# A change to a kernel

A Trainium2 kernel in raw Bass. Each change is traced through the code before it is run; then its result is given, and at the end why.

## The inputs

From the reference program:

~~~python
kernel_name = 'mk_decoder_postln_d2_seqx_r4_55ddc0'
~~~

The reference program's inputs, by name, type and shape:

~~~text
x: float32 [2, 1024, 256]
ctx_1024: float32 [2, 64, 256]
fside_BxSxS2_0: float32 [2, 1024, 64]
L0_attn_w_in: float32 [768, 256]
L0_attn_b_in: float32 [768]
L0_attn_conv_w: float32 [768, 3]
L0_attn_conv_b: float32 [768]
L0_attn_w1: float32 [64, 33]
L0_attn_b1: float32 [64]
L0_attn_w2: float32 [512, 64]
L0_attn_b2: float32 [512]
L0_attn_filt_bias: float32 [2, 256]
L0_attn_filt_decay: float32 [2, 256]
L0_attn_w_out: float32 [256, 256]
L0_attn_b_out: float32 [256]
L0_xattn_Wq: float32 [256, 256]
L0_xattn_bq: float32 [256]
L0_xattn_Wk: float32 [256, 256]
L0_xattn_bk: float32 [256]
L0_ffn_slot_init: float32 [64, 256]
L0_ffn_w1: float32 [512, 128]
L0_ffn_b1: float32 [128]
L0_ffn_w2: float32 [128, 64]
L0_ffn_b2: float32 [64]
L0_ffn_tau: float32 [1]
L0_ffn_Wih: float32 [768, 256]
L0_ffn_Whh: float32 [768, 256]
L0_ffn_bih: float32 [768]
L0_ffn_bhh: float32 [768]
L0_ffn_wq: float32 [256, 64]
L0_ffn_bq: float32 [64]
L0_ffn_wk: float32 [256, 64]
L0_ffn_bk: float32 [64]
L0_ffn_wv: float32 [256, 256]
L0_ffn_bv: float32 [256]
L0_ffn_ln_g: float32 [256]
L0_ffn_ln_b: float32 [256]
L0_ffn_wvp: float32 [256, 256]
L0_ffn_bvp: float32 [256]
L0_ffn_wo: float32 [256, 256]
L0_ffn_bo: float32 [256]
L1_attn_in_proj_w: float32 [768, 256]
L1_attn_in_proj_b: float32 [768]
L1_attn_out_proj_w: float32 [256, 256]
L1_attn_out_proj_b: float32 [256]
L1_xattn_Wq: float32 [256, 256]
L1_xattn_bq: float32 [256]
L1_xattn_Wk: float32 [256, 256]
L1_xattn_bk: float32 [256]
L1_xattn_Wv: float32 [256, 256]
L1_xattn_bv: float32 [256]
L1_xattn_beta_risk: float32 []
L1_xattn_beta_prio: float32 []
L1_xattn_beta_impl: float32 []
L1_ffn_gate_weight: float32 [32, 256]
L1_ffn_e_score_correction_bias: float32 [32]
L1_ffn_experts_gate_up: float32 [32, 256, 256]
L1_ffn_experts_down: float32 [32, 256, 128]
L1_ffn_shared_gate_w: float32 [256, 256]
L1_ffn_shared_up_w: float32 [256, 256]
L1_ffn_shared_down_w: float32 [256, 256]
~~~

## The kernel

This version passes the check below. Parts that the changes do not touch are left out, as marked.

~~~python
from contextlib import ExitStack
import math
import numpy as np
import concourse.bass as bass
from concourse import mybir
F32 = mybir.dt.float32
F32R = mybir.dt.float32r
ALU = mybir.AluOpType
ACT = mybir.ActivationFunctionType
AX = mybir.AxisListType
B, L, D = 2, 1024, 256
TOK = B * L
P = 128
TILES = TOK // P
UNITS = TILES // 2
GROUPS = TILES // 4
KD = D // P
BANK = 512
BLOCKS = L // P
# ... lines 20 to 25 left out
ALL_E = EXPERTS + SHARED
# ... lines 27 to 48 left out
    def chain(self, ins):
        self.mark(ins)
        self.wait()
# ... lines 52 to 85 left out
def cross_weights(nc, d, m, scope, layer):
# ... lines 87 to 95 left out
    sb = lambda n, shape: scope.enter_context(nc.sbuf_tensor(f"x{layer}_{n}", shape, F32))
# ... lines 97 to 138 left out
def slot_weights(nc, d, m, scope):
    R = B * SLOTS
# ... lines 141 to 168 left out
def load_table(a, m, function):
    at = m.tables_loaded = m.tables_loaded + 1
    a.activation(m.unread[:, at:at + 1], m.eps[:, 0:1], function)
def norm_state(nc, m, scope, tag):
    s = Record()
    s.st = scope.enter_context(nc.sbuf_tensor(f"{tag}_st", [P, 2, 2, 6], F32))
    s.mv = scope.enter_context(nc.sbuf_tensor(f"{tag}_mv", [P, UNITS, 2, 2], F32))
    s.std = scope.enter_context(nc.sbuf_tensor(f"{tag}_std", [P, UNITS, 2], F32))
    s.rstd = scope.enter_context(nc.sbuf_tensor(f"{tag}_rstd", [P, UNITS, 2], F32))
    s.shift = scope.enter_context(nc.sbuf_tensor(f"{tag}_shift", [P, UNITS, 2], F32))
    s.out_done, s.summed, s.stats, s.root, s.scaled, s.normed_first, s.normed_second, s.turned, s.xt_done = (
        new_semaphore(nc, m, f"{tag}_{n}") for n in
        ("out_done", "summed", "stats", "root", "scaled", "normed_first", "normed_second", "turned", "xt_done"))
    return s
def norm_sum(v, dve, m, s, u, bank, first=lambda: None):
    x = m.X[:, 2 * u:2 * u + 2, :]
    if bank is not None:
        v.wait_ge(s.out_done, u + 1)
        first()
        v.tensor_tensor(x, m.PS[:, bank, :].rearrange("p (i d) -> p i d", i=2), x, ALU.add).then_inc(s.summed, 1)
        v.wait_ge(s.summed, u + 1)
    for i in range(2):
        dve.mark(v.bn_stats(s.st[:, u % 2, i, :], m.X[:, 2 * u + i, :]))
    dve.wait()
    for i in range(2):
        v.bn_aggr(s.mv[:, u, i, :], s.st[:, u % 2, i, :]).then_inc(s.stats, 1)
def norm_root(a, m, s, u):
    a.wait_ge(s.stats, 2 * u + 2)
    a.activation(s.std[:, u, :], s.mv[:, u, :, 1], ACT.Sqrt, bias=m.eps[:, 0:1]).then_inc(s.root, 1)
def norm_scale(v, dve, s, u):
    v.wait_ge(s.root, u + 1)
    dve.chain(v.reciprocal(s.rstd[:, u, :], s.std[:, u, :]))
    v.scalar_tensor_tensor(s.shift[:, u, :], s.mv[:, u, :, 0], -1.0, s.rstd[:, u, :],
                           ALU.mult, ALU.mult).then_inc(s.scaled, 1)
def norm_first(v, m, s, u):
    v.wait_ge(s.scaled, u + 1)
    x = m.X[:, 2 * u, :]
    v.tensor_scalar(x, x, s.rstd[:, u, 0:1], s.shift[:, u, 0:1], ALU.mult, ALU.add).then_inc(s.normed_first, 1)
def norm_second(a, m, s, u):
    a.wait_ge(s.scaled, u + 1)
    x = m.X[:, 2 * u + 1, :]
    a.activation(x, x, ACT.Identity, bias=s.shift[:, u, 1:2], scale=s.rstd[:, u, 1:2]).then_inc(s.normed_second, 1)
def wait_normed(eng, s, units):
    eng.wait_ge(s.normed_first, units)
    eng.wait_ge(s.normed_second, units)
# ... lines 214 to 239 left out
def convolution_state(nc, m, scope):
    cv = Record()
    sb = lambda n, shape: scope.enter_context(nc.sbuf_tensor(f"cv_{n}", shape, F32))
# ... lines 243 to 328 left out
def hyena_prepare(nc, d, m):
# ... lines 330 to 336 left out
    with ExitStack() as scope:
        sem = lambda n: new_semaphore(nc, m, f"pj_{n}")
        sb = lambda n, shape: scope.enter_context(nc.sbuf_tensor(f"pj_{n}", shape, F32))
        W, padded, taps = sb("w", [P, KD, 3 * D]), sb("padded", [P, 2, B, L + 2]), sb("taps", [P, 2, B, L])
        pe, w1, w2 = sb("pe", [EMB, L]), sb("w1", [EMB, 64]), sb("w2", [65, 2 * D])
        negt, rate, shift = sb("negt", [P, BLOCKS]), sb("rate", [P, 2 * D]), sb("shift", [P, 2 * D])
# ... lines 343 to 356 left out
        with nc.Block(no_gpsimd_drain=True) as block:
            @block.sync
            def _(sp):
# ... lines 360 to 367 left out
                sp.dma_start(shift[:, :], rows_of(d["hy_fbias"])).then_inc(out_loaded, 16)
# ... lines 369 to 372 left out
            def _(pool):
# ... lines 374 to 379 left out
                pool.tensor_tensor(H[:, :, :], H[:, :, :], shift[:, :].unsqueeze(1).to_broadcast([P, BLOCKS, 2 * D]),
# ... lines 381 to 431 left out
            def _(a):
                def decays(first):
                    for i in range(first, first + 4):
# ... lines 435 to 521 left out
def hyena_convolve(nc, d, m):
# ... lines 523 to 534 left out
    with ExitStack() as scope:
        sem = lambda n: new_semaphore(nc, m, f"cv_{n}")
        sb = lambda n, shape: scope.enter_context(nc.sbuf_tensor(f"cv_{n}", shape, F32))
# ... lines 538 to 542 left out
        kept, products, joined, inverses, held, sums, combined, started, scaled, pool_added, added, pool_updated = (
            sem(n) for n in ("kept", "products", "joined", "inverses", "held", "sums", "combined", "started", "scaled",
                             "pool_added", "added", "pool_updated"))
        def combine(eng, k, which):
            eng.wait_ge(sums, 8 * (k + 1))
            if k:
                eng.wait_ge(added, PER_ORDER * (k // 2) + len(SECONDS) * (k % 2))
                eng.wait_ge(started, len(FIRSTS) * ((k + 1) // 2))
                if k > 1:
                    eng.wait_ge(scaled, 4 * (k // 2))
# ... lines 553 to 561 left out
        with nc.Block(no_gpsimd_drain=True) as block:
# ... lines 563 to 608 left out
            def _(a):
# ... lines 610 to 625 left out
                def scale_last(o):
                    a.wait_ge(combined, 16 * o + 16)
                    for n, (block_, g, factor) in enumerate(theirs(FIRSTS) + theirs(SECONDS)):
                        a.activation(T[:, 0, n, :], G[g], ACT.Copy, scale=factor(1)).then_inc(scaled, 1)
# ... lines 630 to 636 left out
                for o in range(ORDERS):
                    if o:
                        a.wait_ge(scaled, 4 * o)
# ... lines 640 to 648 left out
            def _(pool):
# ... lines 650 to 664 left out
                for o in range(ORDERS):
# ... lines 666 to 679 left out
                    for n in range(4):
                        block_ = Y[:, POOL_UPDATES[n % 2], :]
                        pool.wait_ge(scaled, 4 * o + n + 1)
# ... lines 683 to 754 left out
def hyena_out(nc, d, m):
    banks = (4, 5)
    with ExitStack() as scope:
# ... lines 758 to 762 left out
        with nc.Block(no_gpsimd_drain=True) as block:
# ... lines 764 to 812 left out
            def _(a):
                for u in range(UNITS + 3):
# ... lines 815 to 821 left out
                    if 2 <= u <= UNITS + 1:
                        norm_second(a, m, s, u - 2)
# ... lines 824 to 830 left out
            def _(v):
                dve = Steps(v, step)
                for u in range(UNITS + 1):
                    if u < UNITS:
                        v.wait_ge(biased, u + 1)
                        norm_sum(v, dve, m, s, u, u % 4)
                    if u >= 1:
                        norm_scale(v, dve, s, u - 1)
                        norm_first(v, m, s, u - 1)
def cross_attend(nc, d, m, layer):
# ... lines 841 to 843 left out
    with ExitStack() as scope:
        sem = lambda n: new_semaphore(nc, m, f"{tag}_{n}")
        sb = lambda n, shape: scope.enter_context(nc.sbuf_tensor(f"{tag}_{n}", shape, F32))
# ... lines 847 to 859 left out
        with nc.Block(no_gpsimd_drain=True) as block:
# ... lines 861 to 938 left out
            def _(a):
# ... lines 940 to 945 left out
                load_table(a, m, ACT.Sqrt)
                for g in range(GROUPS + 2):
# ... lines 948 to 956 left out
                    if 1 <= g <= GROUPS:
                        for u in (2 * g - 2, 2 * g - 1):
                            norm_root(a, m, s, u)
                        for u in (2 * g - 2, 2 * g - 1):
                            norm_second(a, m, s, u)
# ... lines 962 to 966 left out
            def _(v):
# ... lines 968 to 974 left out
                def shift(g):
# ... lines 976 to 987 left out
                def weigh(g):
# ... lines 989 to 991 left out
                    dve.chain(v.reciprocal(den[:, g, :], den[:, g, :]))
                    v.tensor_tensor(W[:, 4 * g:4 * g + 4, b * KEYS:(b + 1) * KEYS], sg,
                                    den[:, g, :].unsqueeze(2).to_broadcast([P, 4, KEYS]), ALU.mult).then_inc(weighted, 1)
                for g in range(GROUPS):
                    shift(g)
# ... lines 997 to 999 left out
                for g in range(GROUPS):
                    for u in (2 * g, 2 * g + 1):
                        norm_sum(v, dve, m, s, u, 3 + u % 3)
                    if g + 2 < GROUPS:
                        weigh(g + 2)
                    for u in (2 * g, 2 * g + 1):
                        norm_scale(v, dve, s, u)
                    for u in (2 * g, 2 * g + 1):
                        norm_first(v, m, s, u)
# ... lines 1009 to 1015 left out
def slot_route(nc, d, m):
    with ExitStack() as scope:
        sem = lambda n: new_semaphore(nc, m, f"sr_{n}")
        sb = lambda n, shape: scope.enter_context(nc.sbuf_tensor(f"sr_{n}", shape, F32))
# ... lines 1020 to 1028 left out
        with nc.Block(no_gpsimd_drain=True) as block:
# ... lines 1030 to 1036 left out
            def _(t):
# ... lines 1038 to 1060 left out
                def collect(g):
# ... lines 1062 to 1069 left out
                    for i in range(4 * g, 4 * g + 4):
                        first, last = i == 0, i == TILES - 1
                        t.matmul(m.PS[:, 6, 0:D], m.AL[:, i, :], m.X[:, i, :], start=first, stop=last)
                        t.matmul(m.PS[:, 7, 0:1], m.AL[:, i, :], m.ones[:, 0:1], start=first, stop=last)
# ... lines 1074 to 1081 left out
            def _(a):
# ... lines 1083 to 1089 left out
                load_table(a, m, ACT.Gelu)
# ... lines 1091 to 1104 left out
            def _(v):
# ... lines 1106 to 1111 left out
                v.reciprocal(tau[:, :], tau[:, :]).then_inc(tau_step, 1)
                v.wait_ge(tau_step, 3)
                def pick(g):
# ... lines 1115 to 1131 left out
                    dve.chain(v.reciprocal(den[:, q, :], den[:, q, :]))
# ... lines 1133 to 1139 left out
def slot_update(nc, d, m):
    R = B * SLOTS
    with ExitStack() as scope:
        sem = lambda n: new_semaphore(nc, m, f"su_{n}")
        sb = lambda n, shape: scope.enter_context(nc.sbuf_tensor(f"su_{n}", shape, F32))
# ... lines 1145 to 1150 left out
        AB, ABT, y, st, mv, std = sb("ab", [P, R]), sb("abT", [P, R]), sb("y", [P, D]), sb("st", [P, 6]), sb("mv", [P, 2]), sb("std", [P, 1])
        yT, sv, svT = sb("yT", [P, KD, R]), sb("sv", [P, D]), sb("svT", [P, KD, R])
        step, zeroed, bo_added = sem("step"), sem("zeroed"), sem("bo_added")
        names = ("si", "si_turned", "siT", "gates", "rz_in", "rz", "cell_in", "cell", "new", "new_turned", "newT", "qkv",
                 "qk", "val", "scores", "top", "exps", "ab", "ab_turned", "abT", "comm", "stats", "root", "y",
                 "y_turned", "yT", "values", "sv", "sv_turned", "svT", "out")
        made = {n: sem(n) for n in names}
        with nc.Block(no_gpsimd_drain=True) as block:
# ... lines 1159 to 1217 left out
            def _(a):
# ... lines 1219 to 1226 left out
                load_table(a, m, ACT.Exp)
# ... lines 1228 to 1236 left out
                a.activation(std[:, :], mv[:, 1:2], ACT.Sqrt, bias=m.eps[:, 0:1]).then_inc(made["root"], 1)
# ... lines 1238 to 1240 left out
            def _(v):
# ... lines 1242 to 1244 left out
                dve.chain(v.reciprocal(den[:, :], den[:, :]))
# ... lines 1246 to 1266 left out
                dve.chain(v.reciprocal(sm[:, :], sm[:, :]))
# ... lines 1268 to 1274 left out
                v.bn_aggr(mv[:, :], st[:, :]).then_inc(made["stats"], 1)
                v.wait_ge(made["root"], 1)
                dve.chain(v.reciprocal(std[:, :], std[:, :]))
                v.wait_ge(made["stats"], 1)
                dve.chain(v.tensor_scalar(y[:, :], y[:, :], mv[:, 0:1], std[:, 0:1], ALU.subtract, ALU.mult))
# ... lines 1280 to 1313 left out
def norm_scalar_step(a, m, s, u, banks):
    if u < UNITS:
        norm_root(a, m, s, u)
    if 1 <= u <= UNITS:
        norm_second(a, m, s, u - 1)
# ... lines 1319 to 1323 left out
def norm_vector_side(v, dve, m, s):
    for u in range(UNITS + 1):
        if u < UNITS:
            norm_sum(v, dve, m, s, u, u % 4)
        if u >= 1:
            norm_scale(v, dve, s, u - 1)
            norm_first(v, m, s, u - 1)
def axis_attend(nc, d, m):
    J = TILES // B
    with ExitStack() as outer:
        OT = outer.enter_context(nc.sbuf_tensor("OT", [P, KD, TOK], F32))
        with ExitStack() as scope:
            sem = lambda n: new_semaphore(nc, m, f"aa_{n}")
            sb = lambda n, shape: scope.enter_context(nc.sbuf_tensor(f"aa_{n}", shape, F32))
# ... lines 1338 to 1346 left out
            with nc.Block(no_gpsimd_drain=True) as block:
# ... lines 1348 to 1412 left out
                def _(v):
# ... lines 1414 to 1434 left out
                    def weigh(j):
# ... lines 1436 to 1438 left out
                        dve.chain(v.reciprocal(den[:, q, :, :], den[:, q, :, :]))
# ... lines 1440 to 1458 left out
def axis_out(nc, d, m, OT):
    banks = (4, 5)
    with ExitStack() as scope:
# ... lines 1462 to 1466 left out
        with nc.Block(no_gpsimd_drain=True) as block:
# ... lines 1468 to 1502 left out
                        copy_folded(a, m, 7)
            @block.vector
            def _(v):
                dve = Steps(v, step)
                for u in range(UNITS + 1):
                    if u < UNITS:
                        v.wait_ge(biased, u + 1)
                        norm_sum(v, dve, m, s, u, u % 4)
                    if u >= 1:
                        norm_scale(v, dve, s, u - 1)
                        norm_first(v, m, s, u - 1)
def expert_weights(nc, m, mem):
    sb = lambda n, shape, dt=F32: mem.enter_context(nc.sbuf_tensor(n, shape, dt))
    m.XS = [sb(f"XT_{z}", [P, KD, TOK], F32R) for z in ("high", "low")]
    m.GU, m.DN = [sb(f"gu{h}", [P, KD, 2 * P]) for h in range(2)], [sb(f"dn{h}", [P, D]) for h in range(2)]
    m.GUS = [[sb(f"gu{h}{z}", [P, KD, 2 * P], F32R) for z in ("high", "low")] for h in range(2)]
    m.DNS = [[sb(f"dn{h}{z}", [P, D], F32R) for z in ("high", "low")] for h in range(2)]
    m.gate, m.score = sb("gate", [P, KD, EXPERTS]), sb("score", [P, TILES, EXPERTS])
    m.w_loaded, m.w_high, m.w_split = ([new_semaphore(nc, m, f"w_{n}{h}") for h in range(2)] for n in ("loaded", "high", "split"))
    m.gate_loaded, m.logits, m.x_high, m.x_low, m.scored = (
        new_semaphore(nc, m, n) for n in ("gate_loaded", "logits", "x_high", "x_low", "scored"))
def load_expert(sp, d, m, it, h):
    sp.dma_start(m.GU[h][:, :, :], d["guT"][2 * it + h].rearrange("(k p) n -> p k n", p=P)).then_inc(m.w_loaded[h], 16)
    sp.dma_start(m.DN[h][:, :], d["dnT"][2 * it + h]).then_inc(m.w_loaded[h], 16)
def weights_high(a, m, it, h):
    a.wait_ge(m.w_loaded[h], it * 32 + 32)
    for dst, src in ((m.GUS[h][0], m.GU[h]), (m.DNS[h][0], m.DN[h])):
        a.activation(dst[:], src[:], ACT.Copy).then_inc(m.w_high[h], 1)
def weights_low(pool, m, it, h):
    pool.wait_ge(m.w_high[h], 2 * it + 2)
    for dst, src in ((m.GUS[h], m.GU[h]), (m.DNS[h], m.DN[h])):
        pool.tensor_tensor(dst[1][:], src[:], dst[0][:].bitcast(F32), ALU.subtract).then_inc(m.w_split[h], 1)
def x_high(a, m, g):
    part = slice(g * BANK, (g + 1) * BANK)
    a.activation(m.XS[0][:, :, part], m.XT[:, :, part], ACT.Copy).then_inc(m.x_high, 1)
def x_low(pool, m, g):
    part = slice(g * BANK, (g + 1) * BANK)
    pool.wait_ge(m.x_high, g + 1)
    pool.tensor_tensor(m.XS[1][:, :, part], m.XT[:, :, part], m.XS[0][:, :, part].bitcast(F32),
                       ALU.subtract).then_inc(m.x_low, 1)
def gate_logits(t, m, g, bank):
    for i in range(4 * g, 4 * g + 4):
        for k in range(KD):
            ins = t.matmul(m.PS[:, bank, i * EXPERTS:(i + 1) * EXPERTS], m.XT[:, k, i * P:(i + 1) * P], m.gate[:, k, :],
                           start=k == 0, stop=k == KD - 1)
    ins.then_inc(m.logits, 1)
def experts(nc, d, m):
    ROUNDS = ALL_E // 2
    UPR = 2 * GROUPS
    GS = EXPERTS // GROUPS_E
    PARTS = ((0, 0), (0, 1), (1, 0))
    out = d["out"].rearrange("(i p) d -> p i d", p=P)
    with ExitStack() as scope:
        sem = lambda n: new_semaphore(nc, m, f"ex_{n}")
        sb = lambda n, shape, dt=F32: scope.enter_context(nc.sbuf_tensor(f"ex_{n}", shape, dt))
        C = sb("c", [P, TILES, EXPERTS])
        SI, H = sb("si", [P, 2, BANK]), sb("h", [P, 2, BANK])
        HS = [sb(f"h{z}", [P, 2, BANK], F32R) for z in ("high", "low")]
        ebias, biased_score = sb("ebias", [P, EXPERTS]), sb("biased", [P, TILES, EXPERTS])
        group, group_rest, group_top = sb("group", [P, TILES, 12]), sb("group_rest", [P, TILES, 12]), sb("group_top", [P, TILES, 8])
        masked, rest, top, den = sb("masked", [P, TILES, EXPERTS + 2]), sb("rest", [P, TILES, EXPERTS + 2]), sb("top", [P, TILES, 8]), sb("den", [P, TILES])
        s = norm_state(nc, m, scope, "ln")
        gu_done, silu_done, prod_done, high_done, h_done, down_done, acc_done = (
            sem(n) for n in ("gu", "silu", "prod", "high", "h", "down", "acc"))
        loaded, step, stored = sem("loaded"), sem("step"), sem("stored")
        with nc.Block(no_gpsimd_drain=True) as block:
            @block.sync
            def _(sp):
                sp.dma_start(ebias[:, :], rows_of(d["e_bias"])).then_inc(loaded, 16)
                with sp.Fori(1, ROUNDS) as it:
                    for h in range(2):
                        sp.wait_ge(m.w_split[h], 2 * it)
                        load_expert(sp, d, m, it, h)
                for u in range(0, UNITS, 2):
                    wait_normed(sp, s, u + 2)
                    sp.dma_start(out[:, 2 * u:2 * u + 4, :], m.X[:, 2 * u:2 * u + 4, :]).then_inc(stored, 16)
                sp.wait_ge(stored, 16 * UNITS // 2)
            @block.gpsimd
            def _(pool):
                x_low(pool, m, GROUPS - 1)
# ... lines 1583 to 1588 stand in the diff
                    h, g = divmod(u, GROUPS)
                    if g == 0:
                        t.wait_ge(m.w_split[h], 2 * it + 2)
                    if not first:
                        t.wait_ge(prod_done, it * UPR + (u - 1))
                    for part in range(2):
                        for k in range(KD):
                            for n, (w, x) in enumerate(PARTS):
                                ins = t.matmul(m.PS[:, 2 * part + u % 2, :], m.GUS[h][w][:, k, part * P:(part + 1) * P],
                                               m.XS[x][:, k, g * BANK:(g + 1) * BANK],
                                               start=k == 0 and n == 0, stop=k == KD - 1 and n == 2)
                    ins.then_inc(gu_done, 1)
                def down(it, u):
                    h = u // GROUPS
                    n = it * UPR + u
                    t.wait_ge(h_done, n + 1)
                    t.wait_ge(acc_done, n + 1)
                    for i in range(4):
                        for z, (a_, w) in enumerate(PARTS):
                            ins = t.matmul(m.PS[:, 4 + 2 * (u % 2) + i // 2, (i % 2) * D:(i % 2 + 1) * D],
                                           HS[a_][:, u % 2, i * P:(i + 1) * P], m.DNS[h][w][:, :], start=z == 0, stop=z == 2)
                    ins.then_inc(down_done, 1)
                def unit(it, u, ahead=True):
                    if u + 2 < UPR:
                        gate_up(it, u + 2)
                    elif ahead:
                        gate_up(it + 1, u + 2 - UPR)
                    down(it, u)
                t.wait_ge(m.x_low, GROUPS - 1)
                gate_up(0, 0, first=True)
                gate_up(0, 1, first=True)
                t.wait_ge(m.x_low, GROUPS)
                with t.Fori(0, ROUNDS - 1) as it:
                    for u in range(UPR):
                        unit(it, u)
                for u in range(UPR):
                    unit(ROUNDS - 1, u, ahead=False)
            @block.scalar
            def _(a):
                def silu(it, u):
                    a.wait_ge(gu_done, it * UPR + (u + 1))
                    a.activation(SI[:, u % 2, :], m.PS[:, u % 2, :], ACT.Silu).then_inc(silu_done, 1)
                def high(it, u):
                    a.wait_ge(prod_done, it * UPR + (u + 1))
                    a.activation(HS[0][:, u % 2, :], H[:, u % 2, :], ACT.Copy).then_inc(high_done, 1)
                def next_weights(it, h):
                    a.wait_ge(down_done, it * UPR - (UPR - GROUPS * (h + 1)))
                    weights_high(a, m, it, h)
                def turn(it, first=False, last=False):
                    for u in range(UPR):
                        if u + 1 < UPR:
# ... lines 1640 to 1647 stand in the diff
                        if u == GROUPS and not last:
                            next_weights(it + 1, 0)
                silu(0, 0)
                turn(0, first=True)
# ... lines 1652 to 1662 stand in the diff
                def product(it, u):
                    v.wait_ge(silu_done, it * UPR + (u + 1))
                    v.tensor_tensor(H[:, u % 2, :], m.PS[:, 2 + u % 2, :], SI[:, u % 2, :], ALU.mult).then_inc(prod_done, 1)
                def low(it, u):
                    v.wait_ge(high_done, it * UPR + (u + 1))
                    v.tensor_tensor(HS[1][:, u % 2, :], H[:, u % 2, :], HS[0][:, u % 2, :].bitcast(F32),
                                    ALU.subtract).then_inc(h_done, 1)
                def accumulate(it, u, half, shared=False):
                    h, g = divmod(u, GROUPS)
                    if half == 0:
                        v.wait_ge(down_done, it * UPR + (u + 1))
                    for i in (2 * half, 2 * half + 1):
                        x = m.X[:, 4 * g + i, :]
                        y = m.PS[:, 4 + 2 * (u % 2) + i // 2, (i % 2) * D:(i % 2 + 1) * D]
                        if shared:
                            ins = v.tensor_tensor(x, y, x, ALU.add)
                        else:
                            ins = v.scalar_tensor_tensor(x, y, C[:, 4 * g + i, bass.ds(it * 2 + (h - SHARED), 1)], x,
                                                         ALU.mult, ALU.add)
                    if half == 1:
                        ins.then_inc(acc_done, 1)
                def unit(it, u, shared=False, last=False):
                    nxt = (it, u + 1) if u + 1 < UPR else (it + 1, 0)
                    more = u + 1 < UPR or not last
                    if more:
                        product(*nxt)
                    accumulate(it, u, 0, shared)
                    if more:
                        low(*nxt)
                    accumulate(it, u, 1, shared)
                grouped = lambda x: x.rearrange("p i (g e) -> p i g e", g=GROUPS_E)
                def route(n):
                    if n == 0:
                        dve.chain(v.tensor_tensor(biased_score[:, :, :], m.score[:, :, :],
                                                  ebias[:, :].unsqueeze(1).to_broadcast([P, TILES, EXPERTS]), ALU.add))
                        dve.chain(v.tensor_reduce(group[:, :, 0:GROUPS_E], grouped(biased_score[:, :, :]), AX.X, ALU.max))
                        for i in range(TILES):
                            dve.mark(v.max(group_top[:, i, :], group[:, i, 0:GROUPS_E]))
                        dve.wait()
                    elif n == 1:
                        dve.chain(v.memset(group_top[:, :, TOP_GROUPS:8], LOW))
                        for i in range(TILES):
                            dve.mark(v.match_replace(group_rest[:, i, :], group_top[:, i, :], group[:, i, :], HIGH))
                        dve.wait()
                    elif n == 2:
                        dve.chain(v.tensor_tensor(group_rest[:, :, :], group_rest[:, :, :], group[:, :, :], ALU.not_equal))
                        dve.chain(v.tensor_tensor(grouped(masked[:, :, 0:EXPERTS]), grouped(biased_score[:, :, :]),
                                                  group_rest[:, :, 0:GROUPS_E].unsqueeze(3).to_broadcast([P, TILES, GROUPS_E, GS]),
                                                  ALU.mult))
                        dve.chain(v.tensor_scalar(masked[:, :, 0:EXPERTS], masked[:, :, 0:EXPERTS], 0.0, None, ALU.add))
                    elif n == 3:
                        for i in range(TILES):
                            dve.mark(v.max(top[:, i, :], masked[:, i, 0:EXPERTS]))
                        dve.wait()
                    elif n == 4:
                        dve.chain(v.memset(top[:, :, TOP_E:8], LOW))
                        for i in range(TILES):
                            dve.mark(v.match_replace(rest[:, i, :], top[:, i, :], masked[:, i, :], HIGH))
                        dve.wait()
                    elif n == 5:
                        dve.chain(v.tensor_tensor(rest[:, :, 0:EXPERTS], rest[:, :, 0:EXPERTS], masked[:, :, 0:EXPERTS], ALU.not_equal))
                        dve.chain(v.tensor_tensor(m.score[:, :, :], m.score[:, :, :], rest[:, :, 0:EXPERTS], ALU.mult))
                        dve.chain(v.tensor_reduce(den[:, :], m.score[:, :, :], AX.X, ALU.add))
                    elif n == 6:
                        dve.chain(v.tensor_scalar(den[:, :], den[:, :], 1e-20, None, ALU.add))
                        dve.chain(v.reciprocal(den[:, :], den[:, :]))
# ... lines 1729 to 1734 stand in the diff
                product(0, 0)
                low(0, 0)
                v.wait_ge(loaded, 16)
                for u in range(UPR):
                    unit(0, u, shared=True)
                    route(u)
                with v.Fori(1, ROUNDS - 1) as it:
                    for u in range(UPR):
# ... lines 1743 to 1757 stand in the diff
        m.semaphores = []
        sb = lambda n, shape: mem.enter_context(nc.sbuf_tensor(n, shape, F32))
        m.X, m.XT = sb("X", [P, TILES, D]), sb("XT", [P, KD, TOK])
        m.ident, m.cols, m.eps, m.ones = sb("ident", [P, P]), sb("cols", [P, NCOLS]), sb("eps", [P, 1]), sb("ones", [P, P])
        m.unread, m.tables_loaded = sb("unread", [P, 8]), -1
        m.PS = mem.enter_context(nc.psum_tensor("PS", [P, 8, BANK], F32))
        m.FW, m.IV = sb("FW", [P, CLASSES, 3, P]), sb("IV", [P, CLASSES, 3, P])
        with ExitStack() as hyena:
            m.transforms_loaded = new_semaphore(nc, m, "transforms_loaded")
            m.x_loaded = [new_semaphore(nc, m, f"x_loaded{g}") for g in range(GROUPS)]
            m.V = hyena.enter_context(nc.sbuf_tensor("V", [P, 3, BLOCKS, B * D], F32))
            m.H = m.X[:, :, :].rearrange("p i d -> p (i d)").rearrange("p (a n) -> p a n", n=BANK)
            hyena_out_weights(nc, d, m, hyena)
            with ExitStack() as convolution:
                m.cv = convolution_state(nc, m, convolution)
                hyena_prepare(nc, d, m)
                hyena_convolve(nc, d, m)
            cross_weights(nc, d, m, hyena, 0)
            hyena_out(nc, d, m)
            slot_weights(nc, d, m, hyena)
            cross_attend(nc, d, m, 0)
            axis_weights(nc, d, m)
            slot_mixer(nc, d, m)
        end_layer(nc, m)
        cross_weights(nc, d, m, mem, 1)
        axis_attend(nc, d, m)
        expert_weights(nc, m, mem)
        cross_attend(nc, d, m, 1)
        experts(nc, d, m)
def constants():
    f4 = np.float32
    t = np.arange(L, dtype=f4) / f4(L - 1)
    bands = np.arange(EMB, dtype=f4)
    arg = ((t[:, None] * bands[None, :]).astype(f4) * f4(FREQ)).astype(f4)
    peT = np.sin(arg.astype(np.float64)).astype(f4).T
    negt = -t.reshape(BLOCKS, P).T
    p, r, c = np.arange(P)[:, None, None], np.arange(P)[None, None, :], np.arange(CLASSES)[None, :, None]
    turn = (p * (2 * (c + 16 * r) + 1)) % (4 * L) * (np.pi / (2 * L))
    forward = np.stack([np.cos(turn), np.sin(turn), -np.sin(turn)], axis=2)
    inverse = np.ascontiguousarray(forward.transpose(3, 1, 2, 0)) / (L * L)
    return {"peT": peT, "negt": negt, "forward": forward, "inverse": inverse, "ident": np.eye(P)}
def expert_gates(g):
    own = g["L1_ffn_experts_gate_up"].transpose(0, 2, 1)
    gate, up = (g[f"L1_ffn_shared_{n}_w"].reshape(SHARED, P, D) for n in ("gate", "up"))
    return np.concatenate([np.concatenate([gate, up], axis=1).transpose(0, 2, 1), own])
def expert_downs(g):
    own = g["L1_ffn_experts_down"].transpose(0, 2, 1)
    return np.concatenate([g["L1_ffn_shared_down_w"].T.reshape(SHARED, P, D), own])
def kernel(**inputs):
    import concourse.bacc as bacc
    from concourse.bass_utils import run_bass_kernel_spmd
    g = {k: np.asarray(v) for k, v in inputs.items()}
    cols = np.zeros((P, NCOLS), np.float32)
    for name, source in (("b_in", "L0_attn_b_in"), ("conv_b", "L0_attn_conv_b"), ("hy_b1", "L0_attn_b1"),
                         ("x0_bq", "L0_xattn_bq"), ("x0_bk", "L0_xattn_bk"), ("f_b1", "L0_ffn_b1"),
                         ("f_bq", "L0_ffn_bq"), ("f_bk", "L0_ffn_bk"), ("x1_bq", "L1_xattn_bq"), ("x1_bk", "L1_xattn_bk")):
        at, n = COLS[name]
        part = g[source].reshape(n, -1).T
        cols[:part.shape[0], at:at + n] = part
    at, n = COLS["conv_w"]
    cols[:, at:at + n] = g["L0_attn_conv_w"].reshape(6, P, 3).transpose(1, 0, 2).reshape(P, 18)
    x = g["x"].reshape(TOK, D)
    arrays = {
        "x": x, "xT": x.T, "cols": cols,
        "hy_w_inT": g["L0_attn_w_in"].T, "hy_w1T": g["L0_attn_w1"].T, "hy_w2T": g["L0_attn_w2"].T,
        "hy_b2": g["L0_attn_b2"], "hy_decay": g["L0_attn_filt_decay"].reshape(-1),
        "hy_fbias": g["L0_attn_filt_bias"].reshape(-1), "hy_w_outT": g["L0_attn_w_out"].T, "hy_b_out": g["L0_attn_b_out"],
        "ctx": g["ctx_1024"].reshape(B * KEYS, D), "ctxT": g["ctx_1024"].reshape(B * KEYS, D).T,
        "wkT0": g["L0_xattn_Wk"].T, "wq0": g["L0_xattn_Wq"], "wkT1": g["L1_xattn_Wk"].T, "wq1": g["L1_xattn_Wq"],
        "wvT": g["L1_xattn_Wv"].T, "bv": g["L1_xattn_bv"], "table": g["fside_BxSxS2_0"].reshape(TOK, KEYS),
        "betas": np.stack([g[f"L1_xattn_beta_{n}"].reshape(()) for n in ("risk", "prio", "impl")]),
        "slots2": np.tile(g["L0_ffn_slot_init"], (B, 1)), "slotsT2": np.tile(g["L0_ffn_slot_init"], (B, 1)).T,
        "f_wihT": g["L0_ffn_Wih"].T, "f_whhT": g["L0_ffn_Whh"].T,
        **{f"f_{n}": g[f"L0_ffn_{n}"] for n in ("w1", "w2", "b2", "tau", "bih", "bhh", "wq", "wk", "wv", "bv",
                                                "ln_g", "ln_b", "wvp", "bvp", "wo", "bo")},
        "a_inT": g["L1_attn_in_proj_w"].T, "a_in_b": g["L1_attn_in_proj_b"],
        "a_outT": g["L1_attn_out_proj_w"].T, "a_out_b": g["L1_attn_out_proj_b"],
        "gateT": g["L1_ffn_gate_weight"].T, "e_bias": g["L1_ffn_e_score_correction_bias"],
        "guT": expert_gates(g), "dnT": expert_downs(g),
        **constants(),
# ... lines 1838 to 1847 left out
~~~

## The check

Each version is built for the chip and then run in the instruction-level simulator with its race detector on. The run must end, and the outputs must be finite and agree with the reference within bounds. A version can fail by a data race, a semaphore race, a deadlock, NaN or inf, wrong values, a read of memory that it has not written, or a refusal by the build. The simulator fills memory that was never written with NaN and refuses most reads of bytes that still belong to an earlier tile.

## Change 1, to the kernel above

~~~diff
--- before.py
+++ after.py
@@ -1583,6 +1583,8 @@
                 with pool.Fori(1, ROUNDS) as it:
                     for h in range(2):
                         weights_low(pool, m, it, h)
+                for u in range(UNITS - 2):
+                    norm_first(pool, m, s, u)
             @block.tensor
             def _(t):
                 def gate_up(it, u, first=False):
@@ -1640,8 +1642,6 @@
                             silu(it, u + 1)
                         elif not last:
                             silu(it + 1, 0)
-                        else:
-                            load_table(a, m, ACT.Sqrt)
                         high(it, u)
                         if u == 0 and not first:
                             next_weights(it, 1)
@@ -1652,11 +1652,11 @@
                 with a.Fori(1, ROUNDS - 1) as it:
                     turn(it)
                 turn(ROUNDS - 1, last=True)
-                for u in range(UNITS + 1):
-                    if u < UNITS:
+                for units in (range(UNITS - 2), range(UNITS - 2, UNITS)):
+                    for u in units:
                         norm_root(a, m, s, u)
-                    if u >= 1:
-                        norm_second(a, m, s, u - 1)
+                    for u in units:
+                        norm_second(a, m, s, u)
             @block.vector
             def _(v):
                 dve = Steps(v, step)
@@ -1729,6 +1729,15 @@
                         dve.chain(v.tensor_scalar(den[:, :], den[:, :], 2.5, None, ALU.mult))
                         dve.chain(v.tensor_tensor(C[:, :, :], m.score[:, :, :],
                                                   den[:, :].unsqueeze(2).to_broadcast([P, TILES, EXPERTS]), ALU.mult))
+                def norm_group(g):
+                    v.wait_ge(acc_done, ROUNDS * UPR - GROUPS + g + 3)
+                    for u in (2 * g, 2 * g + 1):
+                        norm_sum(v, dve, m, s, u, None)
+                def scale_units(first, end):
+                    v.wait_ge(s.root, end)
+                    dve.chain(v.reciprocal(s.rstd[:, first:end, :], s.std[:, first:end, :]))
+                    v.scalar_tensor_tensor(s.shift[:, first:end, :], s.mv[:, first:end, :, 0], -1.0, s.rstd[:, first:end, :],
+                                           ALU.mult, ALU.mult).then_inc(s.scaled, end - first)
                 v.sem_inc(acc_done, 2)
                 dve.mark(v.memset(group[:, :, GROUPS_E:12], LOW))
                 dve.mark(v.memset(masked[:, :, EXPERTS:EXPERTS + 2], LOW))
@@ -1743,15 +1752,16 @@
                         unit(it, u)
                 for u in range(UPR):
                     unit(ROUNDS - 1, u, last=True)
-                    if u >= GROUPS:
-                        g = u - GROUPS
-                        v.wait_ge(acc_done, ROUNDS * UPR - UPR + u + 3)
-                        for n in (2 * g, 2 * g + 1):
-                            norm_sum(v, dve, m, s, n, None)
-                    if u >= UPR - 2:
-                        for n in range(0, UNITS - 2) if u == UPR - 2 else (UNITS - 2, UNITS - 1):
-                            norm_scale(v, dve, s, n)
-                            norm_first(v, m, s, n)
+                    if u == UPR - 2:
+                        for g in range(GROUPS - 1):
+                            norm_group(g)
+                    if u == UPR - 1:
+                        norm_group(GROUPS - 1)
+                scale_units(0, UNITS - 2)
+                scale_units(UNITS - 2, UNITS)
+                v.wait_ge(s.normed_first, UNITS - 2)
+                for u in (UNITS - 2, UNITS - 1):
+                    norm_first(v, m, s, u)
 def build(nc, d):
     with ExitStack() as mem:
         m = Record()
~~~

### Trace

1. The diff by hunk.
   - Pool: after the `weights_low` loop, `norm_first(pool, m, s, u)` for u = 0..5. This touches `m.X` tiles 0,2,..,10, `s.rstd`, `s.shift`, and the semaphores `s.scaled` (wait) and `s.normed_first` (increment).
   - Scalar, `turn`: the `else: load_table(a, m, ACT.Sqrt)` branch is gone (one column of `m.unread`).
   - Scalar, tail: roots for units 0..5, seconds for 0..5, then roots 6,7 and seconds 6,7.
   - Vector: new helpers `norm_group(g)` (`acc_done`, `s.stats`, `s.st`, `s.mv`) and `scale_units(first, end)` (`s.root`, `s.rstd`, `s.shift`, and `s.scaled` raised by `end - first`).
   - Vector, tail: statistics for groups 0..2 after unit 6 and for group 3 after unit 7, then two scalings, a wait on `normed_first`, and `norm_first` for 6 and 7.

2. Sizes. TILES = 16, UNITS = 8, GROUPS = 4, UPR = 8. Write R for ROUNDS. `UNITS - 2` is 6. Unit u of the norm covers tiles 2u and 2u+1. Group g covers tiles 4g..4g+3, so it is norm units 2g and 2g+1.

3. Can the `acc_done` waits be met? `v.sem_inc(acc_done, 2)` starts it at 2 and each unit adds 1. After `unit(R-1, 6)` the count is 2 + 8(R-1) + 7 = 8R + 1. `norm_group(0)` waits for 8R - 4 + 0 + 3 = 8R - 1, group 1 for 8R, group 2 for 8R + 1. All can be met by increments already issued. Group 3, after unit 7, waits for 8R + 2, the final total. The accumulates with h = 1 run at u = 4..7 with g = 0..3, so group g is final at u = 4+g, whose increment makes 8(R-1)+4+g+1+2 = 8R - 1 + g. Each wait names exactly its group's last add.

4. Do units 6 and 7 of the round stall because the statistics moved? The tensor engine's `down(R-1, 7)` waits for `h_done` and for `acc_done` of 8(R-1)+8 = 8R. Product and low for 7 are issued inside `unit(R-1, 6)`, before the statistics, and `acc_done` is 8R + 1 after it. Nothing there needs the statistics.

5. The statistics buffer `s.st` has two slots, and six units now run back to back. Unit 2 writes `s.st[:, 0]`, which `bn_aggr` of unit 0 reads. Between them stand the two `bn_stats` of unit 1, marked, and `dve.wait()`. VectorE is a strict FIFO queue by the Trainium skill's TensorE page ("ScalarE/VectorE/GpSimdE: 8 strict FIFO"), and the wait covers instructions later than that `bn_aggr`. The same spacing holds for units 3, 4 and 5. The read precedes the overwrite.

6. Scalar tail against vector tail, by hand. `s.stats` gains 2 per unit: 12 after group 2, 16 after group 3.
   - Scalar roots 0..5 wait for 2,4,..,12 and raise `s.root` to 6. Then `norm_second(a, m, s, 0)` waits for `scaled` 1.
   - Vector finishes unit 7 and group 3. Does this need the scalar engine? Unit 7 needs `silu` 7 and `high` 7, both issued inside `turn(R-1, last=True)`, ahead of the roots. Group 3 needs only `acc_done`.
   - `scale_units(0, 6)` waits for root 6, which is met, and raises `scaled` by 6. Scalar seconds 0..5 wait for 1..6, all met. Scalar then roots 6 and 7 on stats 14 and 16, giving root 8.
   - `scale_units(6, 8)` waits for root 8 and raises `scaled` to 8. Seconds 6 and 7 go.
   - Pool's six firsts wait for `scaled` 1..6 and raise `normed_first` to 6. Vector's wait for 6 is then met and it adds 7 and 8.
   There is no cycle.

7. Are the batched operands written? `s.std[:, 0:6, :]` comes from six activations, each counted in `s.root`. `s.mv[:, 0:6, :, 0]` comes from `bn_aggr` on the same engine; the scalar engine waited on `s.stats` of 12 before the sixth root, so the root wait carries that completion too. For 6:8 the figures are 16 and 8. `rstd` is read by `scalar_tensor_tensor` after `dve.chain`, which waits for the reciprocal. Shapes agree at [P, 6, 2] and [P, 2, 2]. The ranges 0:6 and 6:8 are disjoint, so the second scaling does not overwrite what Pool or Scalar may still be reading from the first.

8. Does Pool touch X too early? `norm_first` waits `s.scaled` ≥ u+1, and the first raise is 6, on completion of an instruction that follows the `acc_done` waits and the `bn_stats` reads of groups 0..2. The raise also follows `rstd` through the chain. Pool writes tiles 0,2,..,10, Scalar writes 1,3,..,15, Vector writes 12 and 14, so no two engines write one tile. The GPSIMD warning about cores concerns partitions written by another core; each Pool instruction here updates its own partitions in place and takes scalars from VectorE output behind a semaphore.

9. `s.normed_first` now has two incrementing engines. Could a wait be met by the wrong one? Sync waits for 2, 4, 6 and 8. Vector increments only after `v.wait_ge(s.normed_first, UNITS - 2)`, when Pool's six are complete. So 2, 4 and 6 can only be Pool's, and 8 needs all. Pool's instruction k+1 cannot complete before k, because each core takes its own share in order and completion needs all eight. The count is unambiguous. Sync's last store needs `normed_first` 8, which also covers Pool's work despite `no_gpsimd_drain=True`.

10. Legality of Pool's `tensor_scalar`. All operands (`m.X`, `rstd`, `shift`) are SBUF fp32, so the PSUM ban is not touched, and both pointer scalars share a dtype. The Trainium skill does not say that Pool refuses this operation. Its arithmetic is a multiply and an add in fp32.

11. `then_inc(s.scaled, end - first)` raises a compute semaphore by 6 and by 2. The Trainium skill's overview lists compute semaphores as incremented by 1, beside DMA's 16. Other printed compute instructions all use 1; `sem_inc(acc_done, 2)` is a standalone add. Whether an engine instruction carrying a larger amount is refused is not printed anywhere. This remains the open point; by value the counts fit.

12. The removed `load_table`. It wrote only `m.unread`, which by name and by the printed lines nothing reads, and no semaphore went with it. The build places a table load before each activation that needs one, so `Sqrt` after `Silu` still gets its table. The effect is on time only. Pool's `weights_low` loop ends independently, and `dve` marks stay outside the `Fori` bodies, so the step counts are static.

13. Weighing. Counts, orderings and slots all close. The riskiest new access is Pool's in-place write of `m.X[:, 2 * u, :]`, closed by `v.wait_ge(s.scaled, u + 1)` run on Pool. The residual doubt is the increment by 6 and Pool's `tensor_scalar` at the build. The forecast is a pass.

Verdict before the run: it passes the check (chance of passing: 88 in 100).

### Result

The version passed the check.

## Why change 1 passed

A near version deadlocked:

~~~text
DeadlockException: Deadlock detected!
simulate(): machine quiescent with 24 timeline(s) still parked — deadlock:
  core 0 I-4304: parked on SemWait { wait: SyncWait { sync_type: semaphore, id: 166, ant_name: Some("ln_normed_first"), wait_mode: sem_ge_imm, wait_value: Some(2), wait_reg: None }, receive_overhead_ns: 0 }
  core 0 I-4338: parked on SemWait { wait: SyncWait { sync_type: semaphore, id: 165, ant_name: Some("ln_scaled"), wait_mode: sem_ge_imm, wait_value: Some(1), wait_reg: None }, receive_overhead_ns: 35 }
[cut]
~~~

From that version to this one:

~~~diff
--- before.py
+++ after.py
@@ -1653,9 +1653,9 @@
                     turn(it)
                 turn(ROUNDS - 1, last=True)
-                for u in range(UNITS + 1):
-                    if u < UNITS:
+                for units in (range(UNITS - 2), range(UNITS - 2, UNITS)):
+                    for u in units:
                         norm_root(a, m, s, u)
-                    if u >= 1:
-                        norm_second(a, m, s, u - 1)
+                    for u in units:
+                        norm_second(a, m, s, u)
             @block.vector
             def _(v):
~~~

The version holds because the scalar engine issues all of a batch's roots before any second norm of that batch. The delicate place is the handshake with `scale_units(0, UNITS - 2)`. It begins with `v.wait_ge(s.root, end)`, so vector raises `s.scaled` only after root 6. The changed loop, `for units in (range(UNITS - 2), range(UNITS - 2, UNITS))`, issues roots 0 to 5 on stats 2 to 12, then the seconds that wait for `s.scaled` 1 to 6. Roots 6 and 7 follow and release the second scaling.

The near version kept the interleaved loop. There `norm_second(a, m, s, 0)` comes right after root 1, so `s.root` stops at 2. Vector waits for 6 and `s.scaled` stays 0. The message shows a wait on `ln_scaled` of 1, likely the scalar engine's second or Pool's first `norm_first`; it names neither. The wait on `ln_normed_first` of 2 is likely sync's first `wait_normed`, a consequence. The vector wait on `ln_root` is not in the printed part. The rule that decides comes from the code: an engine's wait holds back its own later roots, and each side waits for the other.

The trace in hindsight. The forecast was right. Step 6 decided it: it ran the scalar order against `scale_units` and found root 6 reached before any wait on `scaled`. It did not set the old interleaving beside it, where `s.root` would stop at 2. The result settles the two doubts of steps 10 and 11 for the build and the simulator only: Pool's `tensor_scalar` and the increments by 6 and by 2 were accepted. The overview page lists compute semaphores as incremented by 1, so the chip's behaviour there is not run. Step 5 and the chain in step 7 rest partly on the body of `Steps`, which is left out apart from `chain`.

To carry over. When per-unit handshakes between two engines become one batched wait, check that the other engine issues every increment of that batch before its first wait on the batch's result.
